# Block loads of the FFN phase: prefetch distance in the sync engine's pipelined steps

A Trainium2 kernel in raw Bass, reviewed for correctness before it was run.

## The reference

~~~python
import numpy as np
import jax
import jax.numpy as jnp
def _softmax(x, axis=-1):
    return jax.nn.softmax(x, axis=axis)
def _gelu(x):
    return jax.nn.gelu(x, approximate=True)
def _silu(x):
    return jax.nn.silu(x)
def _sigmoid(x):
    return jax.nn.sigmoid(x)
def _layernorm(x, axis=-1, eps=1e-05):
    m = jnp.mean(x, axis=axis, keepdims=True)
    v = jnp.var(x, axis=axis, keepdims=True)
    return (x - m) / jnp.sqrt(v + eps)
def _scatter_add(tgt, idx, src, axis=0):
    return tgt.at[idx].add(src)
def _segment_sum(src, seg, n):
    return jax.ops.segment_sum(src, seg, n)
kernel_name = 'mk_seq_preln_d1_jaxref_r8_6539bb'
def setup_inputs(seed: int=0):
    np.random.seed(seed)
    _w = jnp.asarray
    def _L0_attn_setup():
        import jax, jax.numpy as jnp
        import numpy as np
        D_MODEL = 128
        H = 32
        P = 64
        N = 64
        G = 8
        K = 4
        D_INNER = H * P
        CONV_DIM = D_INNER + 2 * G * N
        D_PROJ = 2 * D_INNER + 2 * G * N + H
        GROUP_SIZE = D_INNER // G
        EPS = 1e-05
        def _rmsnorm(x, w):
            var = jnp.mean(jnp.square(x), axis=-1, keepdims=True)
            return x * jax.lax.rsqrt(var + EPS) * w
        def _silu(x):
            return x * jax.nn.sigmoid(x)
        def _mamba_layer(hidden_states, norm_w, in_proj_w, conv_w, conv_b, dt_bias, A_log, D, gate_norm_w, out_proj_w):
            B_, S, _ = hidden_states.shape
            residual = hidden_states
            x = _rmsnorm(hidden_states, norm_w)
            proj = jnp.einsum('bsd,de->bse', x, in_proj_w)
            z = proj[..., :D_INNER]
            xBC = proj[..., D_INNER:D_INNER + CONV_DIM]
            dt_raw = proj[..., D_INNER + CONV_DIM:]
            xc = jnp.swapaxes(xBC, 1, 2)
            xc = jnp.pad(xc, ((0, 0), (0, 0), (K - 1, 0)))
            xc = jax.lax.conv_general_dilated(xc, conv_w[:, None, :], window_strides=(1,), padding='VALID', dimension_numbers=('NCH', 'OIH', 'NCH'), feature_group_count=CONV_DIM)
            xc = xc + conv_b[None, :, None]
            xBC = _silu(jnp.swapaxes(xc, 1, 2))
            xs = xBC[..., :D_INNER].reshape(B_, S, H, P)
            Bg = xBC[..., D_INNER:D_INNER + G * N].reshape(B_, S, G, N)
            Cg = xBC[..., D_INNER + G * N:].reshape(B_, S, G, N)
            Bh = jnp.repeat(Bg, H // G, axis=2)
            Ch = jnp.repeat(Cg, H // G, axis=2)
            dt = jax.nn.softplus(dt_raw + dt_bias)
            A = -jnp.exp(A_log)
            dA = jnp.exp(dt * A)
            def step(h, inp):
                x_t, B_t, C_t, dA_t, dt_t = inp
                h = dA_t[..., None, None] * h + (dt_t[..., None] * x_t)[..., None] * B_t[:, :, None, :]
                y_t = jnp.einsum('bhpn,bhn->bhp', h, C_t)
                return (h, y_t)
            h0 = jnp.zeros((B_, H, P, N), hidden_states.dtype)
            tm = lambda a: jnp.swapaxes(a, 0, 1)
            _, y = jax.lax.scan(step, h0, (tm(xs), tm(Bh), tm(Ch), tm(dA), tm(dt)))
            y = jnp.swapaxes(y, 0, 1)
            y = y + D[None, None, :, None] * xs
            y = y.reshape(B_, S, D_INNER)
            g = y * _silu(z)
            gg = g.reshape(B_, S, G, GROUP_SIZE)
            var = jnp.mean(jnp.square(gg), axis=-1, keepdims=True)
            g = (gg * jax.lax.rsqrt(var + EPS)).reshape(B_, S, D_INNER) * gate_norm_w
            out = jnp.einsum('bsd,de->bse', g, out_proj_w)
            return residual + out
        key = jax.random.key(seed)
        ks = jax.random.split(key, 6)
        B_, S = (1, 256)
        sc = lambda k, shape, s=0.02: jax.random.normal(k, shape, jnp.float32) * s
        return {'hidden_states': jax.random.normal(ks[0], (B_, S, D_MODEL), jnp.float32), 'norm_w': jnp.ones((D_MODEL,), jnp.float32), 'in_proj_w': sc(ks[1], (D_MODEL, D_PROJ)), 'conv_w': sc(ks[2], (CONV_DIM, K), 0.1), 'conv_b': jnp.zeros((CONV_DIM,), jnp.float32), 'dt_bias': sc(ks[3], (H,), 0.5), 'A_log': jnp.log(jnp.arange(1, H + 1, dtype=jnp.float32)), 'D': jnp.ones((H,), jnp.float32), 'gate_norm_w': jnp.ones((D_INNER,), jnp.float32), 'out_proj_w': sc(ks[4], (D_INNER, D_MODEL))}
    _L0_attn_in = _L0_attn_setup()
    def _L0_ffn_setup():
        import jax, jax.numpy as jnp
        import numpy as np
        LN_EPS = 1e-05
        def layer_norm(x, g, b):
            mu = jnp.mean(x, axis=-1, keepdims=True)
            var = jnp.mean(jnp.square(x - mu), axis=-1, keepdims=True)
            return (x - mu) * jax.lax.rsqrt(var + LN_EPS) * g + b
        def ternary_quant(w):
            scale = 1.0 / jnp.clip(jnp.mean(jnp.abs(w)), 1e-05)
            wq = jnp.clip(jnp.round(w * scale), -1.0, 1.0) / scale
            return w + jax.lax.stop_gradient(wq - w)
        key = jax.random.key(seed)
        ks = jax.random.split(key, 3)
        dim, hidden = (128, 512)
        B, S = (8, 128)
        x = jax.random.normal(ks[0], (B, S, dim), dtype=jnp.float32)
        w1 = jax.random.normal(ks[1], (hidden, dim), dtype=jnp.float32) * 0.02
        w2 = jax.random.normal(ks[2], (dim, hidden), dtype=jnp.float32) * 0.02
        return {'x': x, 'ln1_g': jnp.ones((dim,), jnp.float32), 'ln1_b': jnp.zeros((dim,), jnp.float32), 'w1': w1, 'b1': jnp.zeros((hidden,), jnp.float32), 'ln2_g': jnp.ones((hidden,), jnp.float32), 'ln2_b': jnp.zeros((hidden,), jnp.float32), 'w2': w2, 'b2': jnp.zeros((dim,), jnp.float32)}
    _L0_ffn_in = _L0_ffn_setup()
    _d = {'L0_attn_hidden_states': _L0_attn_in['hidden_states'], 'L0_attn_norm_w': _L0_attn_in['norm_w'], 'L0_attn_in_proj_w': _L0_attn_in['in_proj_w'], 'L0_attn_conv_w': _L0_attn_in['conv_w'], 'L0_attn_conv_b': _L0_attn_in['conv_b'], 'L0_attn_dt_bias': _L0_attn_in['dt_bias'], 'L0_attn_A_log': _L0_attn_in['A_log'], 'L0_attn_D': _L0_attn_in['D'], 'L0_attn_gate_norm_w': _L0_attn_in['gate_norm_w'], 'L0_attn_out_proj_w': _L0_attn_in['out_proj_w'], 'L0_ffn_ln1_g': _L0_ffn_in['ln1_g'], 'L0_ffn_ln1_b': _L0_ffn_in['ln1_b'], 'L0_ffn_w1': _L0_ffn_in['w1'], 'L0_ffn_b1': _L0_ffn_in['b1'], 'L0_ffn_ln2_g': _L0_ffn_in['ln2_g'], 'L0_ffn_ln2_b': _L0_ffn_in['ln2_b'], 'L0_ffn_w2': _L0_ffn_in['w2'], 'L0_ffn_b2': _L0_ffn_in['b2']}
    _x0 = _d['L0_attn_hidden_states']
    _d['L0_attn_hidden_states'] = jax.random.normal(jax.random.fold_in(jax.random.key(seed), 1), (8, 512, 128), dtype=_x0.dtype)
    del _x0
    return _d
def reference(L0_attn_hidden_states, L0_attn_norm_w, L0_attn_in_proj_w, L0_attn_conv_w, L0_attn_conv_b, L0_attn_dt_bias, L0_attn_A_log, L0_attn_D, L0_attn_gate_norm_w, L0_attn_out_proj_w, L0_ffn_ln1_g, L0_ffn_ln1_b, L0_ffn_w1, L0_ffn_b1, L0_ffn_ln2_g, L0_ffn_ln2_b, L0_ffn_w2, L0_ffn_b2):
    def _L0_attn_ref(hidden_states, norm_w, in_proj_w, conv_w, conv_b, dt_bias, A_log, D, gate_norm_w, out_proj_w):
        import jax, jax.numpy as jnp
        import numpy as np
        D_MODEL = 128
        H = 32
        P = 64
        N = 64
        G = 8
        K = 4
        D_INNER = H * P
        CONV_DIM = D_INNER + 2 * G * N
        D_PROJ = 2 * D_INNER + 2 * G * N + H
        GROUP_SIZE = D_INNER // G
        EPS = 1e-05
        def _rmsnorm(x, w):
            var = jnp.mean(jnp.square(x), axis=-1, keepdims=True)
            return x * jax.lax.rsqrt(var + EPS) * w
        def _silu(x):
            return x * jax.nn.sigmoid(x)
        def _mamba_layer(hidden_states, norm_w, in_proj_w, conv_w, conv_b, dt_bias, A_log, D, gate_norm_w, out_proj_w):
            B_, S, _ = hidden_states.shape
            residual = hidden_states
            x = _rmsnorm(hidden_states, norm_w)
            proj = jnp.einsum('bsd,de->bse', x, in_proj_w)
            z = proj[..., :D_INNER]
            xBC = proj[..., D_INNER:D_INNER + CONV_DIM]
            dt_raw = proj[..., D_INNER + CONV_DIM:]
            xc = jnp.swapaxes(xBC, 1, 2)
            xc = jnp.pad(xc, ((0, 0), (0, 0), (K - 1, 0)))
            xc = jax.lax.conv_general_dilated(xc, conv_w[:, None, :], window_strides=(1,), padding='VALID', dimension_numbers=('NCH', 'OIH', 'NCH'), feature_group_count=CONV_DIM)
            xc = xc + conv_b[None, :, None]
            xBC = _silu(jnp.swapaxes(xc, 1, 2))
            xs = xBC[..., :D_INNER].reshape(B_, S, H, P)
            Bg = xBC[..., D_INNER:D_INNER + G * N].reshape(B_, S, G, N)
            Cg = xBC[..., D_INNER + G * N:].reshape(B_, S, G, N)
            Bh = jnp.repeat(Bg, H // G, axis=2)
            Ch = jnp.repeat(Cg, H // G, axis=2)
            dt = jax.nn.softplus(dt_raw + dt_bias)
            A = -jnp.exp(A_log)
            dA = jnp.exp(dt * A)
            def step(h, inp):
                x_t, B_t, C_t, dA_t, dt_t = inp
                h = dA_t[..., None, None] * h + (dt_t[..., None] * x_t)[..., None] * B_t[:, :, None, :]
                y_t = jnp.einsum('bhpn,bhn->bhp', h, C_t)
                return (h, y_t)
            h0 = jnp.zeros((B_, H, P, N), hidden_states.dtype)
            tm = lambda a: jnp.swapaxes(a, 0, 1)
            _, y = jax.lax.scan(step, h0, (tm(xs), tm(Bh), tm(Ch), tm(dA), tm(dt)))
            y = jnp.swapaxes(y, 0, 1)
            y = y + D[None, None, :, None] * xs
            y = y.reshape(B_, S, D_INNER)
            g = y * _silu(z)
            gg = g.reshape(B_, S, G, GROUP_SIZE)
            var = jnp.mean(jnp.square(gg), axis=-1, keepdims=True)
            g = (gg * jax.lax.rsqrt(var + EPS)).reshape(B_, S, D_INNER) * gate_norm_w
            out = jnp.einsum('bsd,de->bse', g, out_proj_w)
            return residual + out
        return _mamba_layer(hidden_states, norm_w, in_proj_w, conv_w, conv_b, dt_bias, A_log, D, gate_norm_w, out_proj_w)
    def _L0_ffn_ref(x, ln1_g, ln1_b, w1, b1, ln2_g, ln2_b, w2, b2):
        import jax, jax.numpy as jnp
        import numpy as np
        LN_EPS = 1e-05
        def layer_norm(x, g, b):
            mu = jnp.mean(x, axis=-1, keepdims=True)
            var = jnp.mean(jnp.square(x - mu), axis=-1, keepdims=True)
            return (x - mu) * jax.lax.rsqrt(var + LN_EPS) * g + b
        def ternary_quant(w):
            scale = 1.0 / jnp.clip(jnp.mean(jnp.abs(w)), 1e-05)
            wq = jnp.clip(jnp.round(w * scale), -1.0, 1.0) / scale
            return w + jax.lax.stop_gradient(wq - w)
        h = layer_norm(x, ln1_g, ln1_b)
        h = jnp.einsum('bsd,hd->bsh', h, ternary_quant(w1)) + b1
        h = jax.nn.gelu(h, approximate=False)
        h = layer_norm(h, ln2_g, ln2_b)
        out = jnp.einsum('bsh,dh->bsd', h, ternary_quant(w2)) + b2
        return out
    x = L0_attn_hidden_states
    x = x + _L0_attn_ref(_layernorm(x, axis=-1), L0_attn_norm_w, L0_attn_in_proj_w, L0_attn_conv_w, L0_attn_conv_b, L0_attn_dt_bias, L0_attn_A_log, L0_attn_D, L0_attn_gate_norm_w, L0_attn_out_proj_w)
    x = x + _L0_ffn_ref(_layernorm(x, axis=-1), L0_ffn_ln1_g, L0_ffn_ln1_b, L0_ffn_w1, L0_ffn_b1, L0_ffn_ln2_g, L0_ffn_ln2_b, L0_ffn_w2, L0_ffn_b2)
    return x
_drawn_inputs = setup_inputs
def setup_inputs(seed=0):
    import zlib
    import numpy as np
    out = dict(_drawn_inputs(seed))
    spreads = {'L0_attn_norm_w': (1.0, 0.2),
     'L0_attn_conv_b': (0.0, 0.1),
     'L0_attn_D': (1.0, 0.2),
     'L0_attn_gate_norm_w': (1.0, 0.2),
     'L0_ffn_ln1_g': (1.0, 0.6),
     'L0_ffn_ln1_b': (0.0, 0.647),
     'L0_ffn_b1': (0.0, 0.1),
     'L0_ffn_ln2_g': (1.0, 0.563),
     'L0_ffn_ln2_b': (0.0, 0.606),
     'L0_ffn_b2': (0.0, 0.1)}
    factors = {'L0_attn_dt_bias': 28.228, 'L0_attn_A_log': 64.0}
    for name, (base, spread) in spreads.items():
        noise = np.random.default_rng([zlib.crc32(name.encode()), seed]).standard_normal(out[name].shape)
        drawn = base * np.exp(spread * noise) if base else spread * noise
        out[name] = jnp.asarray(drawn.astype(out[name].dtype))
    for name, factor in factors.items():
        out[name] = (out[name] * factor).astype(out[name].dtype)
    return out
~~~

## The kernel before

This version passed the check below.

Parts that the change does not touch are left out, as marked.

~~~python
from contextlib import ExitStack
import numpy as np
import concourse.bass as bass
from concourse import mybir
F32 = mybir.dt.float32
F32R = mybir.dt.float32r
BF16 = mybir.dt.bfloat16
ALU = mybir.AluOpType
ACT = mybir.ActivationFunctionType
AX_X = mybir.AxisListType.X
P = 128
NB, S, DM = 8, 512, 128
H, HP, G, NS, KW = 32, 64, 8, 64, 4
DI = H * HP
CH = S // P
NCH = NB * CH
UNITS, R = G // 2, 4
SLOTS = UNITS * R
TILES = 10
CONVS = 6
HID = 512
HT = HID // P
EPS = 1e-5
MAGIC = 1.5 * 2.0 ** 23
Z0, X0, B0, C0, DT0 = 0, DI, 2 * DI, 2 * DI + G * NS, 2 * DI + 2 * G * NS
DPROJ = DT0 + H
PLAN = [[2], [3, 4], [0, 1], [5]]
CONV_ORDER = [(q, t) for q in range(UNITS) for r in range(R) for t in PLAN[r]]
NCONV = len(CONV_ORDER)
# ... lines 30 to 38 left out
TAP = tap_numbers()
NTAP = len(TAP)
LAG_SSD, LAG_M, LAG_STATE, LAG_Y, LAG_SUM, LAG_VAR, LAG_FACTOR, LAG_NORM, LAG_OUT = 4, 5, 6, 7, 8, 12, 13, 14, 15
QUANT_SLOT = 7
XN_SLOT = 7
XO_SLOT = LAG_OUT
def back(b, n, lag):
    m = n - lag
    while m < 0:
        b, m = b - 1, m + SLOTS
    if isinstance(b, int) and not 0 <= b < NB:
        return None
    return b, m
def following(b):
    return None if isinstance(b, int) and b + 1 >= NB else b + 1
def misc_plan():
    plan = []
# ... lines 56 to 71 left out
MISC = misc_plan()
PR_ORDER = [(0, 0), (0, 1), (1, 0), (0, 2), (1, 1), (0, 3), (1, 2), (1, 3)]
PIECE = NB * S // 4
ROOT_STEPS = (2, 10)
DT_STEPS = 16
def pr_rest_of(part, piece):
    return PR_ORDER.index((part, piece)) + 1
PROJ = [(4 * q + r, t) for q in range(UNITS) for r in range(R) for t in PLAN[r] + ["z"]]
assert len(PROJ) % 2 == 0
FIRST_BANKS = (0, 4, 1, 5, 6, 7)
# ... lines 82 to 87 left out
def build(nc, hid_in, norm_w, in_w, conv_w, conv_b, dt_bias, a_log, d_skip, gnorm_w, out_w,
          ln1_g, ln1_b, w1, b1, ln2_g, ln2_b, w2, b2, out):
    ctx = ExitStack()
    with ctx:
        def sb(name, shape, dt=F32):
            return ctx.enter_context(nc.sbuf_tensor(name, shape, dt))
        def pb(name, shape, dt=F32):
            return ctx.enter_context(nc.psum_tensor(name, shape, dt))
        def sem(name):
            return ctx.enter_context(nc.semaphore(name))
# ... lines 98 to 126 left out
        xn_dram = nc.dram_tensor("xn_scratch", (P, NCH, DM), F32, kind="Internal").ap()
        res_dram = nc.dram_tensor("residual_scratch", (P, NCH, DM), F32, kind="Internal").ap()
        x1_dram = nc.dram_tensor("x1_scratch", (P, NCH, DM), F32, kind="Internal").ap()
# ... lines 130 to 153 left out
        def xn_of(ring, b):
            return ring[:, bass.ds(b % 2, 1), :].rearrange("p a s -> p (a s)")
        def chan_of(q, t):
            return 0 if t == 0 else 1 + (CONVS - 1) * (q % 2) + t - 1
        bank = [pb(f"bank{i}", [P, S]) for i in range(8)]
        proj_bank, bc_bank, misc_bank, y_bank, out_bank = bank[0:2], bank[2:4], bank[4:6], bank[6], bank[7]
        def tile_bank(b, n, t):
            if isinstance(b, int) and b == 0 and n < R:
                return bank[FIRST_BANKS[CONV_ORDER.index((0, t))]]
            return proj_bank[proj_position(n, t) % 2]
# ... lines 164 to 248 left out
        hbd_done = sem("hbd_done")
        y_ready = sem("y_ready")
        skipped = sem("skipped")
        gated_done = sem("gated_done")
        sq_done = sem("sq_done")
        ssum_step = sem("ssum_step")
        var_ready = sem("var_ready")
        var_copied = sem("var_copied")
        rstd_done = sem("rstd_done")
        rexp_done = sem("rexp_done")
        rbc_ready = sem("rbc_ready")
        rbc_copied = sem("rbc_copied")
        normed = sem("normed")
        out_copied = sem("out_copied")
        xo_ready = sem("xo_ready")
        x1_done = sem("x1_done")
        pr_scan = sem("pr_scan")
        dt_aux = sem("dt_aux")
        out_step = sem("out_step")
        f_loaded = [sem("f_loaded_even"), sem("f_loaded_odd")]
        f_xstats = sem("f_xstats")
        f_xaggr = sem("f_xaggr")
        f_xeps = sem("f_xeps")
        f_xr = sem("f_xr")
        f_xn = sem("f_xn")
        f_xb = sem("f_xb")
        f_t = sem("f_t")
        f_tcopy = sem("f_tcopy")
        f_mm1 = sem("f_mm1")
        f_h = sem("f_h")
        f_gelu = sem("f_gelu")
        f_hstats = sem("f_hstats")
        f_haggr = sem("f_haggr")
        f_heps = sem("f_heps")
        f_hr = sem("f_hr")
        f_nrm = sem("f_nrm")
        f_nt = sem("f_nt")
        f_ntcopy = sem("f_ntcopy")
        f_mm2 = sem("f_mm2")
        f_out = sem("f_out")
        f_stored = sem("f_stored")
        b_load = sem("b_load")
        q_load = sem("q_load")
        q_ones = sem("q_ones")
        q_abs = sem("q_abs")
        q_tot = sem("q_tot")
        q_step = sem("q_step")
        q_t = sem("q_t")
        q_copied = sem("q_copied")
        def after(eng, s, per, b, i):
            if isinstance(b, int) and b * per + i + 1 <= 0:
                return
            eng.wait_ge(s, b * per + (i + 1))
        def raw_t(i):
            return work[:, 1024 * i:1024 * i + 1024].rearrange("p (c d) -> p c d", d=DM)
        qw, qt = conv[:, 0:2, :], conv[:, 2:4, :]
        ones = xn_stage[:, 0, :]
        qs = xn_stage[:, 1, :]
        fx = cbs[:, :, :].rearrange("p a (c d) -> p a c d", d=DM)
        fres = gflat.rearrange("p (c d) -> p c d", d=DM)
        fxn = xdt[:, 0, :].rearrange("p (c d) -> p c d", d=DM)
        fxt = xdt[:, 1, :]
        bias1 = xdt[:, 2, :]
        bias2 = xdt[:, 3, 0:DM]
        fh = gate[:, :, :]
        fge = lm[:, :, :, :].rearrange("p (k a) b s -> p k (a b) s", k=2)
        fnt = cdec[:, :, :]
        fst = sq[:, :]
        bn_x = fst[:, 0:6 * CH].rearrange("p (c k) -> p c k", k=6)
        mv_x = fst[:, 32:32 + 2 * CH].rearrange("p (c k) -> p c k", k=2)
        ve_x, r_x = fst[:, 48:48 + CH], fst[:, 64:64 + CH]
        bn_h = fst[:, 128:128 + 6 * CH].rearrange("p (c k) -> p c k", k=6)
        mv_h = fst[:, 160:160 + 2 * CH].rearrange("p (c k) -> p c k", k=2)
        ve_h, r_h = fst[:, 176:176 + CH], fst[:, 192:192 + CH]
        h_bank = (bank[1], bank[2], bank[6], bank[7])
        def ffn_steps(step, loop):
            for i in range(-1, 2):
                step(i, i % 2, i // 2)
            with loop(1, NB // 2 - 1) as k:
                step(k * 2, 0, k)
                step(k * 2 + 1, 1, k)
            for i in range(NB - 2, NB + 2):
                step(i, i % 2, i // 2)
        def there(i, shift):
            return not isinstance(i, int) or 0 <= i + shift < NB
        def reach(eng, s, value, per, more=0):
            if isinstance(value, int) and value * per + more <= 0:
                return
            eng.wait_ge(s, value * per + more)
        def tile_sources(q):
            found = []
            bsrc = raw_w2[:, P * q:P * q + P]
            csrc = raw_w2[:, G * NS + P * q:G * NS + P * q + P]
            found.append((0, (bsrc, lambda w: w[:, q, 0, :])))
            found.append((1, (csrc, lambda w: w[:, q, 1, :])))
            for t0, at in ((2, X0), (CONVS, Z0)):
                src = raw_w[:, at + 512 * q:at + 512 * q + 512].rearrange("p (a r d) -> p r a d", a=2, r=R)
                found.append((t0, (src, lambda w, t0=t0: w[:, q, t0:t0 + R, :].rearrange("p r (a d) -> p r a d", a=2))))
            return found
        NSMALL = 2 + 2 * UNITS * 4 + 4 + 4
        def misc_position(kind, n, k=0):
            return [j for j, x in enumerate(MISC) if x[0] == n and x[1] == kind][k]
        def misc_of(kind, n, k=0):
            return misc_bank[misc_position(kind, n, k) % 2][:, :]
        block = ctx.enter_context(nc.Block())
        @block.sync
        def _(sp):
            x_v = hid_in.rearrange("b (c p) d -> p (b c) d", p=P)
            for i in range(4):
                sp.dma_start(xg[i], x_v[:, 8 * i:8 * i + 8, :]).then_inc(x_loaded[i], 16)
            with nc.allow_non_contiguous_dma(reason="small parameters"):
                sp.dma_start(nw[:, :], norm_w.rearrange("(p o) -> p o", o=1)).then_inc(w2_loaded, 16)
            sp.dma_start(raw_w2, in_w[:, 4096:DPROJ]).then_inc(w2_loaded, 16)
            sp.dma_start(raw_w, in_w[:, 0:4096]).then_inc(w_loaded, 16)
            with nc.allow_non_contiguous_dma(reason="small parameters"):
                sp.dma_start(dtb[:, :], dt_bias.rearrange("(o h) -> o h", o=1).broadcast_to([P, H])).then_inc(small_loaded, 16)
                sp.dma_start(alog[:, :], a_log.rearrange("(o h) -> o h", o=1).broadcast_to([P, H])).then_inc(small_loaded, 16)
                for a in range(2):
                    half = slice(HP * a, HP * a + HP)
                    for q in range(UNITS):
                        sp.dma_start(cw[half, q, 2:CONVS, :],
                                     conv_w[0:DI].rearrange("(q a r p) k -> q a p r k", q=UNITS, a=2, r=R)[q, a]).then_inc(small_loaded, 16)
                        sp.dma_start(cb_bias[half, q, 2:CONVS],
                                     conv_b[0:DI].rearrange("(q a r p) -> q a p r", q=UNITS, a=2, r=R)[q, a]).then_inc(small_loaded, 16)
                        sp.dma_start(gnw[half, R * q:R * q + R],
                                     gnorm_w.rearrange("(q a r p) -> q a p r", q=UNITS, a=2, r=R)[q, a]).then_inc(small_loaded, 16)
                        sp.dma_start(dskip[half, R * q:R * q + R],
                                     d_skip.rearrange("(q a r) -> q a r", q=UNITS, a=2)[q, a:a + 1].broadcast_to([HP, R])).then_inc(small_loaded, 16)
                for t, at in ((0, DI), (1, DI + G * NS)):
                    sp.dma_start(cw[:, :, t, :], conv_w[at:at + G * NS].rearrange("(q p) k -> p q k", p=P)).then_inc(small_loaded, 16)
                    sp.dma_start(cb_bias[:, :, t], conv_b[at:at + G * NS].rearrange("(q p) -> p q", p=P)).then_inc(small_loaded, 16)
                sp.dma_start(fg1[:, :], ln1_g.rearrange("(p o) -> p o", o=1)).then_inc(small_loaded, 16)
                sp.dma_start(fb1[:, :], ln1_b.rearrange("(p o) -> p o", o=1)).then_inc(small_loaded, 16)
                sp.dma_start(fg2[:, :], ln2_g.rearrange("(t p) -> p t", p=P)).then_inc(small_loaded, 16)
                sp.dma_start(fb2[:, :], ln2_b.rearrange("(t p) -> p t", p=P)).then_inc(small_loaded, 16)
            for a in range(2):
                src = out_w.rearrange("(q a r p) d -> a p q r d", q=UNITS, a=2, r=R)[a]
                for q in range(UNITS):
                    sp.dma_start(w_out[HP * a:HP * a + HP, R * q:R * q + R, :], src[:, q]).then_inc(wo_loaded, 16)
            for i in range(4):
                sp.wait_ge(xn_done, i + 1)
                sp.dma_start(xn_dram[:, 8 * i:8 * i + 8, :], raw_t(i)).then_inc(xn_stored, 16)
            for i in range(4):
                sp.wait_ge(resid, i + 1)
                sp.dma_start(res_dram[:, 8 * i:8 * i + 8, :], xg[i]).then_inc(res_stored, 16)
            sp.wait_ge(res_stored, 64)
            sp.wait_ge(xn_stored, 64)
            def batch(b):
                if following(b) is not None:
                    sp.wait_ge(xnt_ready, b + 1)
                    sp.dma_start(xn_stage[:, :, :], xn_dram[:, bass.ds((b + 1) * CH, CH), :]).then_inc(staged, 16)
                if not (isinstance(b, int) and b == 0):
                    sp.wait_ge(x1_done, b)
                    sp.dma_start(x1_dram[:, bass.ds((b - 1) * CH, CH), :], r_stage[:, :, :]).then_inc(x1_stored, 16)
                    sp.wait_ge(x1_stored, b * 16)
                if not (isinstance(b, int) and b == NB):
                    sp.dma_start(r_stage[:, :, :], res_dram[:, bass.ds(b * CH, CH), :]).then_inc(res_loaded, 16)
            batch(0)
            with sp.Fori(1, NB - 1) as b:
                batch(b)
            batch(NB - 1)
            sp.wait_ge(silu_done, NB * NCONV)
            sp.dma_start(qw[:, 0, :].rearrange("p (t d) -> p t d", d=DM), w1.rearrange("(t p) d -> p t d", p=P)).then_inc(q_load, 16)
            sp.dma_start(qw[:, 1, :], w2).then_inc(q_load, 16)
            batch(NB)
            out_v = out.rearrange("b (c p) d -> b p c d", p=P)
            def store(j):
                sp.wait_ge(f_out, j + 1)
                sp.dma_start(out_v[bass.ds(j, 1)].rearrange("b p c d -> p (b c) d"), fres[:, bass.ds(j * CH, CH), :]).then_inc(f_stored, 16)
            def step(i, par, k):
                if there(i, 1):
                    reach(sp, f_xn, i, CH)
                    sp.dma_start(fx[:, 1 - par, :, :], x1_dram[:, bass.ds((i + 1) * CH, CH), :]).then_inc(f_loaded[1 - par], 16)
                if isinstance(i, int) and i == -1:
                    sp.dma_start(bias1[:, :], b1.rearrange("(o h) -> o h", o=1).broadcast_to([P, HID])).then_inc(b_load, 16)
                if isinstance(i, int) and i == 0:
                    sp.dma_start(bias2[:, :], b2.rearrange("(o h) -> o h", o=1).broadcast_to([P, DM])).then_inc(b_load, 16)
                    sp.dma_start(fres, x1_dram).then_inc(b_load, 16)
                if there(i, -2):
                    store(i - 2)
            ffn_steps(step, sp.Fori)
            sp.wait_ge(f_stored, 16 * NB)
        @block.gpsimd
        def _(gp):
            gp.memset(ident4[:, :], 0.0).then_inc(consts, 1)
            gp.memset(ident_b[:, :], 0.0).then_inc(consts, 1)
            gp.memset(sel[:, :, :], 0.0).then_inc(consts, 1)
            gp.memset(neghalf[:, :], -0.5).then_inc(consts, 1)
            gp.memset(inv_dm[:, :], 1.0 / DM).then_inc(consts, 1)
            gp.memset(eps_c[:, :], EPS).then_inc(consts, 1)
            gp.memset(one_c[:, :], 1.0).then_inc(consts, 1)
            gp.memset(zeros, 0.0).then_inc(consts, 1)
            gp.memset(blockones[:, :], 0.0).then_inc(consts, 1)
            gp.memset(hbd[:, :, :, :], 0.0).then_inc(consts, 1)
            gp.wait_ge(consts, 10)
            gp.affine_select(out=ident_b[:, :], in_=ident_b[:, :], compare_op=ALU.not_equal, fill=1.0, base=0,
                             pattern=[[-1, P]], channel_multiplier=1).then_inc(consts, 1)
            i4 = ident4[:, :].rearrange("p (c i) -> p c i", c=CH)
            gp.affine_select(out=i4, in_=i4, compare_op=ALU.not_equal, fill=1.0, base=0,
                             pattern=[[0, CH], [-1, P]], channel_multiplier=1).then_inc(consts, 1)
            for k in range(3):
                gp.wait_ge(consts, 12 + UNITS * k)
                part = sel[32 * k:32 * k + 32, :, :]
                part = part.rearrange("k (q r) (a c) -> k q r a c", r=R, a=2)
                for q in range(UNITS):
                    gp.affine_select(out=part[:, q], in_=part[:, q], compare_op=ALU.not_equal, fill=1.0, base=-8 * q,
                                     pattern=[[-1, R], [-4, 2], [0, P]], channel_multiplier=1).then_inc(consts, 1)
            for a in range(2):
                gp.wait_ge(consts, 12 + 3 * UNITS + a)
                gp.memset(blockones[HP * a:HP * a + HP, a:a + 1], 1.0).then_inc(consts, 1)
            gp.wait_ge(consts, 26)
            for i in range(4):
                gp.wait_ge(t_done, i + 1)
                gp.tensor_tensor(xg[i], xg[i], xc[i], ALU.add).then_inc(resid, 1)
            n_hi = 0
            for q in range(UNITS):
                for t0, src in tile_sources(q):
                    n_hi += 1
                    gp.wait_ge(whi, n_hi)
                    gp.tensor_tensor(src[1](w_lo), src[0], src[1](w_hi).bitcast(F32), ALU.subtract).then_inc(wlo, 1)
            gp.wait_ge(da_part, 3)
            gp.wait_ge(da_rest, 2)
            gp.memset(da_split[0:1, :], 0.0).then_inc(da_split_done, 1)
            gp.wait_ge(pr_rest, len(PR_ORDER))
            def slot(b, n):
                q, r = divmod(n, R)
                if back(b, n, LAG_NORM) is not None:
                    bb, m = back(b, n, LAG_NORM)
                    v = m // R
                    after(gp, rbc_copied, UNITS, bb, v)
                    after(gp, sq_done, SLOTS, bb, m)
                    gp.tensor_tensor(gated[:, v % 2, m % R, :], gated[:, v % 2, m % R, :], rbs[:, :], ALU.mult).then_inc(normed, 1)
                ssd = back(b, n, LAG_M)
                if ssd is not None:
                    bb, m = ssd
                    mq, mr = divmod(m, R)
                    after(gp, xdt_done, SLOTS, bb, m)
                    after(gp, scanned, 2 * SLOTS, bb, 2 * m + 1)
                    after(gp, s_ready, SLOTS, bb, m - 2)
                    for a in range(2):
                        ldec = (lm[:, mr, a, :].rearrange("p (c i) -> p c i", c=CH)[:, 0:CH - 1, P - 1:P]
                                .broadcast_to([P, CH - 1, HP]))
                        gp.tensor_tensor(xw[:, mr % 2, :, HP * a:HP * a + HP],
                                         xdt[:, mr, :].rearrange("p (c d) -> p c d", c=CH)[:, 0:CH - 1, HP * a:HP * a + HP],
                                         ldec, ALU.mult).then_inc(xw_done, 1)
                    after(gp, cb_copied, 2 * UNITS, bb, 2 * mq + 1)
                    after(gp, xw_done, 2 * SLOTS, bb, 2 * m + 1)
                    gp.tensor_tensor(lm[:, mr, :, :], lm[:, mr, :, :], cbs[:, :, :], ALU.mult).then_inc(m_done, 1)
                yy = back(b, n, LAG_SUM)
                if yy is not None and yy[1] % R > 0:
                    bb, m = yy
                    after(gp, sq_done, SLOTS, bb, m)
                    after(gp, ssum_step, 3 * UNITS, bb, 3 * (m // R) + m % R - 2)
                    gp.tensor_tensor(ssum[:, m // R % 2, :], ssum[:, m // R % 2, :], sq[:, :], ALU.add).then_inc(ssum_step, 1)
                if r == 0 and back(b, n, LAG_VAR) is not None:
                    bb, m = back(b, n, LAG_VAR)
                    v = m // R
                    after(gp, var_copied, UNITS, bb, v)
                    after(gp, rexp_done, UNITS, bb, v - 1)
                    gp.tensor_tensor(rtok[:, :], vtok[:, :], neghalf[:, 0:2 * CH], ALU.pow).then_inc(rstd_done, 1)
            for n in range(SLOTS):
                slot(0, n)
            with gp.Fori(1, NB - 1) as b:
                for n in range(SLOTS):
                    slot(b, n)
            for b in (NB - 1, NB):
                for n in range(SLOTS):
                    slot(b, n)
            gp.wait_ge(xo_ready, NB)
            def step(i, par, k):
                if there(i, 1):
                    reach(gp, f_xaggr, i, CH, 2 * CH)
                    gp.tensor_tensor(ve_x, mv_x[:, :, 1], eps_c[:, 0:CH], ALU.add).then_inc(f_xeps, 1)
                    reach(gp, f_xeps, i, 1, 2)
                    reach(gp, f_xn, i, CH, CH)
                    gp.tensor_tensor(r_x, ve_x, neghalf[:, 0:CH], ALU.pow).then_inc(f_xr, 1)
                if there(i, -1):
                    reach(gp, f_haggr, i, CH)
                    gp.tensor_tensor(ve_h, mv_h[:, :, 1], eps_c[:, 0:CH], ALU.add).then_inc(f_heps, 1)
                    reach(gp, f_heps, i, 1)
                    reach(gp, f_nrm, i, CH, -CH)
                    gp.tensor_tensor(r_h, ve_h, neghalf[:, 0:CH], ALU.pow).then_inc(f_hr, 1)
                if isinstance(i, int) and i == 0:
                    gp.wait_ge(b_load, 48)
                    gp.tensor_tensor(fres, fres, bias2[:, :].unsqueeze(1).broadcast_to([P, NCH, DM]), ALU.add).then_inc(f_xb, 1)
            ffn_steps(step, gp.Fori)
        @block.scalar
        def _(act):
            for i in range(4):
                act.wait_ge(cent, i + 1)
                act.activation(raw_t(i), xc[i], ACT.Square).then_inc(sqd, 1)
            for k in range(2):
                act.wait_ge(rstep_v, ROOT_STEPS[k])
                act.activation(root, var_eps, ACT.Sqrt).then_inc(rstep_a, 1)
            for b in range(NB):
                if b == 1:
                    act.wait_ge(w2_loaded, 32)
                    act.activation(raw_w2, raw_w2, ACT.Copy, scale=nw[:, :]).then_inc(w_norm, 1)
                act.wait_ge(xn_t, b + 1)
                if b >= 2:
                    act.wait_ge(dt_mm, b - 1)
                act.activation(xn_cm[b % 2][:, :], bank[b % 2][:, :], ACT.Copy).then_inc(xn_copied, 1)
            act.wait_ge(xnt_ready, 1)
            act.activation(xn_hi[:, 0, :], bank[6][:, :], ACT.Copy).then_inc(hi_done, 1)
            act.wait_ge(dt_raw, 2)
            act.activation(wk[1], wk[0], ACT.Abs).then_inc(raw_parts, 1)
            act.wait_ge(raw_parts, 1)
            act.activation(wk[1], wk[1], ACT.Exp, scale=-1.0).then_inc(dtstep_a, 1)
            act.wait_ge(dt_aux, 2)
            act.activation(aexp[:, :, :], aexp[:, :, :], ACT.Exp).then_inc(dtstep_a, 1)
            act.wait_ge(w_loaded, 16)
            act.activation(raw_w, raw_w, ACT.Copy, scale=nw[:, :]).then_inc(w_norm, 1)
            act.wait_ge(w_norm, 2)
            for q in range(UNITS):
                for t0, src in tile_sources(q):
                    act.activation(src[1](w_hi), src[0], ACT.Copy).then_inc(whi, 1)
            act.wait_ge(wo_loaded, 16 * 2 * UNITS)
            act.wait_ge(small_loaded, NSMALL * 16)
            for k in range(SLOTS):
                act.activation(w_out[:, k, :], w_out[:, k, :], ACT.Copy, scale=gnw[:, k:k + 1]).then_inc(wo_scaled, 1)
            act.wait_ge(dtstep_v, DT_STEPS)
            act.activation(wk[4], wk[4], ACT.Exp, scale=-1.0).then_inc(dtstep_a, 1)
            act.wait_ge(dtstep_a, 3)
            act.wait_ge(xn_stored, 64)
            parts = da_split.rearrange("p (c k h) -> p c k h", k=3, h=H)
            def da_copy(k):
                act.wait_ge(da_rest, k)
                act.activation(parts[:, :, k, :], (wk[4], wk[2], wk[3])[k].rearrange("p (c h) -> p c h", h=H), ACT.Copy).then_inc(da_part, 1)
            def pr_copies(high, mid):
                if high is not None:
                    act.wait_ge(pr_scan, (high + 1) * 2 * CH)
                    act.activation(pr_parts[0:H, PIECE * high:PIECE * (high + 1)], prod[:, PIECE * high:PIECE * (high + 1)], ACT.Copy).then_inc(pr_high, 1)
                if mid is not None:
                    act.wait_ge(pr_rest, pr_rest_of(0, mid))
                    tok = slice(PIECE * mid, PIECE * (mid + 1))
                    act.activation(pr_parts[H:2 * H, tok], prod_rest[:, tok], ACT.Copy).then_inc(pr_mid, 1)
                    act.wait_ge(pr_mid, mid + 1)
                    act.activation(prod[:, tok], pr_parts[H:2 * H, tok], ACT.Copy).then_inc(pr_back, 1)
            def da_rows(i):
                act.wait_ge(da_t, i + 1)
                act.activation(da_parts[:, S * i:S * i + S], bank[6 + i % 2][0:96, 0:S // 2].bitcast(BF16), ACT.Copy).then_inc(da_copied, 1)
            da_copy(0)
            pr_copies(0, None)
# ... lines 592 to 597 left out
            def slot(b, n):
                q, r = divmod(n, R)
                real = not (isinstance(b, int) and b == NB)
                st = back(b, n, LAG_STATE + 1)
                if st is not None:
# ... lines 603 to 707 left out
            for k in range(2):
                act.wait_ge(q_t, k + 1)
                act.activation((w1t, w2t)[k][:, :], bank[k][:, :], ACT.Copy).then_inc(q_copied, 1)
            def step(i, par, k):
                if there(i, 0):
                    for c in range(CH):
                        reach(act, f_h, i, CH, c + 1)
                        reach(act, f_nt, i, HT, -HT)
                        act.activation(fge[:, par, c, :], fh[:, c, :], ACT.Gelu).then_inc(f_gelu, 1)
                if there(i, 1):
                    reach(act, f_t, i, 1, 2)
                    reach(act, f_mm1, i, CH, CH)
                    act.activation(fxt, bank[0][:, :], ACT.Identity, scale=fg1[:, :], bias=fb1[:, :]).then_inc(f_tcopy, 1)
                if there(i, -1):
                    for t in range(HT):
                        reach(act, f_nt, i, HT, t + 1 - HT)
# ... lines 724 to 729 left out
        def _(dve):
            V = nc.vector
# ... lines 732 to 843 left out
            def slot(b, n):
                q, r = divmod(n, R)
                real = not (isinstance(b, int) and b == NB)
                ssd, state, yy = back(b, n, LAG_SSD), back(b, n, LAG_STATE), back(b, n, LAG_Y)
                def scans():
# ... lines 849 to 854 left out
                def x_times_dt():
                    bb, m = ssd
                    mq, mr = divmod(m, R)
                    after(dve, xt_ready, SLOTS, bb, m)
                    dt_b = (dt_all[:, bass.ds(bb * CH, CH), 8 * mq + mr:8 * mq + mr + 5:4]
                            .unsqueeze(3).broadcast_to([P, CH, 2, HP]))
                    V.tensor_tensor(xdt[:, mr, :].rearrange("p (c a d) -> p c a d", c=CH, a=2),
# ... lines 862 to 983 left out
            dve.wait_ge(xo_ready, NB)
            def step(i, par, k):
                def last_aggr(mv, bn, s):
                    V.bn_aggr(mv[:, CH - 1, :], bn[:, CH - 1, :]).then_inc(s, 1)
                if there(i, 1):
                    for c in range(CH):
                        if c == 0:
                            reach(dve, f_loaded[1 - par], k + par, 16, 16)
                            reach(dve, f_xn, i, CH, CH)
                        else:
                            reach(dve, f_xstats, i, CH, CH + c)
                        V.bn_stats(bn_x[:, c, :], fx[:, 1 - par, c, :]).then_inc(f_xstats, 1)
                        if c > 0:
                            V.bn_aggr(mv_x[:, c - 1, :], bn_x[:, c - 1, :]).then_inc(f_xaggr, 1)
                    reach(dve, f_xstats, i, CH, 2 * CH)
                    if not there(i, 0):
                        last_aggr(mv_x, bn_x, f_xaggr)
                if there(i, 0):
                    for c in range(CH):
                        reach(dve, f_mm1, i, CH, c + 1)
                        reach(dve, f_gelu, i, CH, c + 1 - CH)
                        if isinstance(i, int) and i == 0:
                            dve.wait_ge(b_load, 16)
                        V.tensor_tensor(fh[:, c, :], h_bank[c][:, :], bias1[:, :], ALU.add).then_inc(f_h, 1)
                        if c == 0 and there(i, 1):
                            last_aggr(mv_x, bn_x, f_xaggr)
                if there(i, -1):
                    for c in range(CH):
                        reach(dve, f_gelu, i, CH, c + 1 - CH)
                        reach(dve, f_hstats, i, CH, c - CH)
                        if c == 0:
                            reach(dve, f_nrm, i, CH, -CH)
                        V.bn_stats(bn_h[:, c, :], fge[:, 1 - par, c, :]).then_inc(f_hstats, 1)
                        if c > 0:
                            V.bn_aggr(mv_h[:, c - 1, :], bn_h[:, c - 1, :]).then_inc(f_haggr, 1)
                    reach(dve, f_hstats, i, CH)
                if there(i, 1):
                    reach(dve, f_xr, i, 1, 2)
                    reach(dve, f_t, i, 1, 1)
                    for c in range(CH):
                        V.tensor_scalar(fxn[:, c, :], fx[:, 1 - par, c, :], mv_x[:, c, 0:1], r_x[:, c:c + 1],
                                        ALU.subtract, ALU.mult).then_inc(f_xn, 1)
                        if c == 0 and there(i, -1):
                            last_aggr(mv_h, bn_h, f_haggr)
                elif there(i, -1):
                    last_aggr(mv_h, bn_h, f_haggr)
                if there(i, -2):
                    reach(dve, f_mm2, i, 1, -1)
                    dve.wait_ge(f_xb, 1)
                    place = fres[:, bass.ds((i - 2) * CH, CH), :]
                    V.tensor_tensor(place, bank[5][:, :].rearrange("p (c d) -> p c d", d=DM), place, ALU.add).then_inc(f_out, 1)
                if there(i, -1):
                    reach(dve, f_hr, i, 1)
                    for c in range(CH):
                        V.tensor_scalar(fge[:, 1 - par, c, :], fge[:, 1 - par, c, :], mv_h[:, c, 0:1], r_h[:, c:c + 1],
                                        ALU.subtract, ALU.mult).then_inc(f_nrm, 1)
            ffn_steps(step, dve.Fori)
        @block.tensor
        def _(pe):
            MM, TR = nc.tensor.matmul, nc.tensor.transpose
# ... lines 1044 to 1077 left out
            def misc_free(b, n, kind, k=0):
                at = misc_position(kind, n, k)
                bb = b
                while True:
                    at -= 2
                    if at < 0:
                        at, bb = at + len(MISC), bb - 1
                        if isinstance(bb, int) and bb < 0:
                            return
                    pn, pkind, lag, pk = MISC[at]
# ... lines 1088 to 1108 left out
            def proj_free(b, i):
                bb = b
                while True:
                    i -= 2
                    if i < 0:
                        i, bb = i + len(PROJ), bb - 1
                        if isinstance(bb, int) and bb < 0:
                            return
                    pn, pt = PROJ[i]
# ... lines 1118 to 1124 left out
            def project(b, n, t, who):
                q = n // R
                bb, m = who
                if isinstance(b, int) and b == 0 and n < R:
                    out_b = tile_bank(b, n, t)[:, :]
                else:
# ... lines 1131 to 1140 left out
            def spread(bb, m, k):
# ... lines 1142 to 1145 left out
                else:
                    after(pe, cdec_done, SLOTS, bb, pm)
                if isinstance(bb, int) and (bb, m, k) == (0, 0, 0):
                    pe.wait_ge(pr_rest, len(PR_ORDER))
                first = (0, P, HP)[k]
                MM(bc_bank[i % 2][:, :], sel[:, m, first:first + P], (pr_parts if k == 2 else da_parts)[:, bass.ds(bb * S, S)],
                   start=True, stop=True).then_inc(bc_ready, 1)
            def slot(b, n):
                q, r = divmod(n, R)
                real = not (isinstance(b, int) and b == NB)
                ssd = back(b, n, LAG_SSD)
                if isinstance(b, int) and (b, n) == (0, R):
                    pe.wait_ge(tap, NTAP // UNITS)
                if ssd is not None:
# ... lines 1160 to 1286 left out
            pe.wait_ge(q_copied, 2)
            def step(i, par, k):
                if there(i, -2):
                    reach(pe, f_ntcopy, i, HT, -HT)
                    reach(pe, f_out, i, 1, -2)
# ... lines 1292 to 1295 left out
                    last.then_inc(f_mm2, 1)
                if there(i, 1):
                    reach(pe, f_xn, i, CH, 2 * CH)
                    reach(pe, f_tcopy, i, 1, 1)
                    for c in range(CH):
# ... lines 1301 to 1303 left out
                    for c in range(CH):
                        reach(pe, f_h, i, CH, c + 1)
                        MM(h_bank[c][:, :], fxt[:, P * c:P * c + P], w1t[:, :], start=True, stop=True).then_inc(f_mm1, 1)
                if there(i, -1):
                    for t in range(HT):
                        reach(pe, f_nrm, i, CH)
                        reach(pe, f_ntcopy, i, HT, t - 1 - HT)
                        for c in range(CH):
                            last = TR(bank[3 + t % 2][:, P * c:P * c + P], fge[:, 1 - par, c, P * t:P * t + P], ident)
                        last.then_inc(f_nt, 1)
            ffn_steps(step, pe.Fori)
_INS = ["L0_attn_hidden_states", "L0_attn_norm_w", "L0_attn_in_proj_w", "L0_attn_conv_w", "L0_attn_conv_b",
# ... lines 1316 to 1318 left out
def kernel(**inputs):
# ... lines 1320 to 1324 left out
    for name in _INS:
        a = _np.ascontiguousarray(inputs[name])
        arrays[f"in_{name}"] = a
        args.append(nc.dram_tensor(f"in_{name}", a.shape, mybir.dt.from_np(a.dtype), kind="ExternalInput").ap())
    out = nc.dram_tensor("out_tokens", (NB, S, DM), F32, kind="ExternalOutput").ap()
# ... lines 1330 to 1333 left out
~~~

## The change

The FFN phase streams eight x1 blocks from DRAM through the two halves of `fx`. The change issues the loads of blocks 1 to 7 one step earlier. Blocks 0 and 1 are both requested at step -1, and step i then requests block i+2 into the half that block i has just left. The `f_xn` wait moves up by one block to match, so that the DMA latency is hidden behind a full step of compute.

~~~diff
--- before.py
+++ after.py
@@ -415,11 +415,13 @@
             def store(j):
                 sp.wait_ge(f_out, j + 1)
                 sp.dma_start(out_v[bass.ds(j, 1)].rearrange("b p c d -> p (b c) d"), fres[:, bass.ds(j * CH, CH), :]).then_inc(f_stored, 16)
             def step(i, par, k):
-                if there(i, 1):
-                    reach(sp, f_xn, i, CH)
-                    sp.dma_start(fx[:, 1 - par, :, :], x1_dram[:, bass.ds((i + 1) * CH, CH), :]).then_inc(f_loaded[1 - par], 16)
+                if isinstance(i, int) and i == -1:
+                    sp.dma_start(fx[:, 0, :, :], x1_dram[:, 0:CH, :]).then_inc(f_loaded[0], 16)
+                if there(i, 2):
+                    reach(sp, f_xn, i, CH, CH)
+                    sp.dma_start(fx[:, par, :, :], x1_dram[:, bass.ds((i + 2) * CH, CH), :]).then_inc(f_loaded[par], 16)
                 if isinstance(i, int) and i == -1:
                     sp.dma_start(bias1[:, :], b1.rearrange("(o h) -> o h", o=1).broadcast_to([P, HID])).then_inc(b_load, 16)
                 if isinstance(i, int) and i == 0:
                     sp.dma_start(bias2[:, :], b2.rearrange("(o h) -> o h", o=1).broadcast_to([P, DM])).then_inc(b_load, 16)
~~~

## The check

The check is the build for the chip, then a run in the instruction-level simulator with its race detector on. The run must end, and the outputs must be finite and agree with the reference within bounds. The ways it can end:

A. it passes
B. a data race: two accesses to the same memory (SBUF, PSUM or DRAM) that nothing orders, a PSUM bank conflict among them
C. a semaphore race: a wait that different increments can meet, or an increment or clear that is not ordered with a wait and can change what the wait sees
D. deadlock or hang: instructions wait on each other for ever, whether the build finds the cycle, the simulator stops, or the run times out
E. NaN or inf turns up in an output or on the way
F. wrong values: finite, but they differ from the reference by more than the check allows
G. a read of memory that was never written or still holds another tile's data, or an access out of bounds
H. the build refuses the kernel: no space, an operand or instruction that the hardware rules do not allow, or a check of the builder such as low-precision accumulation
I. the chip stops the program with an error

## The review, before the run

Only the sync engine's `step` changes. The doubtful points are reuse of `fx`, the counts on `f_loaded`, a possible cycle through SP, and ordering that the old placement gave by accident.

**Block to half.** Step -1 has `par` 1. It loads block 0 into `fx[:, 0]` explicitly and block 1 into `fx[:, par]`, which is half 1. Step i loads block i+2 into half `par`, and i+2 has the parity of i. DVE at step i reads block i+1 from `fx[:, 1 - par]`. These agree.

**Coverage.** `Fori(1, NB // 2 - 1)` runs k = 1 and 2, so i = 2 to 5. The loads are 0 and 1 at step -1, 2 at step 0, 3 at step 1, and 4 to 7 in the loop. At i = 6, `there(6, 2)` is false. Eight blocks are each loaded once, and no index passes 7.

**Counts.** DVE waits `reach(dve, f_loaded[1 - par], k + par, 16, 16)`.
- i = -1 asks even >= 16.
- i = 0 asks odd >= 16.
- i = 1 asks even >= 32.
- i = 5 asks even >= 64.
- i = 6 asks odd >= 64.

Each half receives four loads, 64 in all, in that order.

**Reuse of a half.** Block i+2 overwrites block i. SP waits `reach(sp, f_xn, i, CH, CH)`, so f_xn >= 4(i+1). DVE increments `f_xn` four times per block, so this covers all four `tensor_scalar` reads of block i. The `bn_stats` reads come earlier, closed by `reach(dve, f_xstats, i, CH, 2 * CH)`. At i = -1 the value is 0 and there is no wait, which is right for the first load of half 1.

**Two DMAs on one semaphore.** Block 2's load is issued after f_xn >= 4, which follows DVE's wait on even >= 16. Two loads of one parity are therefore never in flight together. The even and odd loads have separate semaphores.

**First use of half 1.** `fx` is a view of `cbs`. In the old code SP reached block 1's load at step 0 with no wait after step -1, because `reach` returned at 0. The ordering against the Mamba phase is unchanged: `batch(NB)` waits for x1_done and then for x1_stored >= 128. That second wait also covers the DRAM read of blocks 0 and 1.

**Deadlock.** At step 0 SP now waits f_xn >= 4 before it issues `bias2` and `fres`.
- DVE's step -1 needs only block 0, GpSimd's first `f_xr` and its own counts.
- GpSimd's `b_load` wait for 48 stands at the end of its step 0, after `r_x`.
- DVE's wait for 16 needs bias1, issued at step -1.
- DVE's step i needs the load from SP step i-1. That load waits on DVE step i-2, and the store before it (SP step i-2, block i-4) also waits on DVE step i-2. No cycle appears.

**Ordering lost.** The old load for DVE step i followed SP's store wait on f_out >= i-2; the new one follows f_out >= i-3. The f_xn bound it carries, 4i, is the same as before. DVE waits on `f_xn`, `f_hstats` and `f_nrm` itself before it reuses `bn_x` and `bn_h`. PE waits on `f_out` for bank 5. Each store waits on its own `f_out`. In the code shown, nothing needs the lost edge.

**b_load.** DVE's wait for 16 while three DMAs share the semaphore is the place that deserves the least trust. The DMA page of the Trainium skill warns that later DMAs can fill such a count. The passing version issued all three with no wait between them. This version delays bias2 and fres until f_xn >= 4, so the exposure can only shrink.

**Shapes and numerics.** `fx[:, par, :, :]` and `x1_dram[:, 0:CH, :]` are both [128, 4, 128] in F32. The dynamic offset has the same form as before. No arithmetic changes.

Chances: A 95%, B 1.5%, C 1.5%, D 1%, E 0.2%, F 0.3%, G 0.2%, H 0.2%, I 0.1%.

Forecast: A.

## The result

The version failed with a semaphore race.

~~~text
SemaphoreRace: DVE (I-5349) waits for semaphore $211 b_load >= 16, which can be met by SP (I-179) (incremented it to 16) and also by SP (I-183) (incremented it to 48): on hardware the wait may pass after either.
~~~

## The repair

A later version passed the same check. Against the failing version:

~~~diff
--- before.py
+++ after.py
@@ -281,18 +281,19 @@
         f_haggr = sem("f_haggr")
         f_heps = sem("f_heps")
         f_hr = sem("f_hr")
         f_nrm = sem("f_nrm")
         f_nt = sem("f_nt")
         f_ntcopy = sem("f_ntcopy")
         f_mm2 = sem("f_mm2")
         f_out = sem("f_out")
         f_stored = sem("f_stored")
+        b1_load = sem("b1_load")
         b_load = sem("b_load")
         q_load = sem("q_load")
         q_ones = sem("q_ones")
         q_abs = sem("q_abs")
         q_tot = sem("q_tot")
         q_step = sem("q_step")
         q_t = sem("q_t")
         q_copied = sem("q_copied")
         def after(eng, s, per, b, i):
@@ -416,19 +417,19 @@
                 sp.wait_ge(f_out, j + 1)
                 sp.dma_start(out_v[bass.ds(j, 1)].rearrange("b p c d -> p (b c) d"), fres[:, bass.ds(j * CH, CH), :]).then_inc(f_stored, 16)
             def step(i, par, k):
                 if isinstance(i, int) and i == -1:
                     sp.dma_start(fx[:, 0, :, :], x1_dram[:, 0:CH, :]).then_inc(f_loaded[0], 16)
                 if there(i, 2):
                     reach(sp, f_xn, i, CH, CH)
                     sp.dma_start(fx[:, par, :, :], x1_dram[:, bass.ds((i + 2) * CH, CH), :]).then_inc(f_loaded[par], 16)
                 if isinstance(i, int) and i == -1:
-                    sp.dma_start(bias1[:, :], b1.rearrange("(o h) -> o h", o=1).broadcast_to([P, HID])).then_inc(b_load, 16)
+                    sp.dma_start(bias1[:, :], b1.rearrange("(o h) -> o h", o=1).broadcast_to([P, HID])).then_inc(b1_load, 16)
                 if isinstance(i, int) and i == 0:
                     sp.dma_start(bias2[:, :], b2.rearrange("(o h) -> o h", o=1).broadcast_to([P, DM])).then_inc(b_load, 16)
                     sp.dma_start(fres, x1_dram).then_inc(b_load, 16)
                 if there(i, -2):
                     store(i - 2)
             ffn_steps(step, sp.Fori)
             sp.wait_ge(f_stored, 16 * NB)
         @block.gpsimd
         def _(gp):
@@ -525,19 +526,19 @@
                     reach(gp, f_xn, i, CH, CH)
                     gp.tensor_tensor(r_x, ve_x, neghalf[:, 0:CH], ALU.pow).then_inc(f_xr, 1)
                 if there(i, -1):
                     reach(gp, f_haggr, i, CH)
                     gp.tensor_tensor(ve_h, mv_h[:, :, 1], eps_c[:, 0:CH], ALU.add).then_inc(f_heps, 1)
                     reach(gp, f_heps, i, 1)
                     reach(gp, f_nrm, i, CH, -CH)
                     gp.tensor_tensor(r_h, ve_h, neghalf[:, 0:CH], ALU.pow).then_inc(f_hr, 1)
                 if isinstance(i, int) and i == 0:
-                    gp.wait_ge(b_load, 48)
+                    gp.wait_ge(b_load, 32)
                     gp.tensor_tensor(fres, fres, bias2[:, :].unsqueeze(1).broadcast_to([P, NCH, DM]), ALU.add).then_inc(f_xb, 1)
             ffn_steps(step, gp.Fori)
         @block.scalar
         def _(act):
             for i in range(4):
                 act.wait_ge(cent, i + 1)
                 act.activation(raw_t(i), xc[i], ACT.Square).then_inc(sqd, 1)
             for k in range(2):
                 act.wait_ge(rstep_v, ROOT_STEPS[k])
@@ -999,19 +1000,19 @@
                             V.bn_aggr(mv_x[:, c - 1, :], bn_x[:, c - 1, :]).then_inc(f_xaggr, 1)
                     reach(dve, f_xstats, i, CH, 2 * CH)
                     if not there(i, 0):
                         last_aggr(mv_x, bn_x, f_xaggr)
                 if there(i, 0):
                     for c in range(CH):
                         reach(dve, f_mm1, i, CH, c + 1)
                         reach(dve, f_gelu, i, CH, c + 1 - CH)
                         if isinstance(i, int) and i == 0:
-                            dve.wait_ge(b_load, 16)
+                            dve.wait_ge(b1_load, 16)
                         V.tensor_tensor(fh[:, c, :], h_bank[c][:, :], bias1[:, :], ALU.add).then_inc(f_h, 1)
                         if c == 0 and there(i, 1):
                             last_aggr(mv_x, bn_x, f_xaggr)
                 if there(i, -1):
                     for c in range(CH):
                         reach(dve, f_gelu, i, CH, c + 1 - CH)
                         reach(dve, f_hstats, i, CH, c - CH)
                         if c == 0:
                             reach(dve, f_nrm, i, CH, -CH)
~~~

## Which parts matter

Each of these was run through the same check:

- only the part of the repair at lines 290 to 290 (from `b_load = sem("b_load")`) of the failing version: failed with a semaphore race, as before
- only the part of the repair at lines 534 to 534 (from `gp.wait_ge(b_load, 48)`) of the failing version: failed with a semaphore race, as before
- the repair without its part at lines 425 to 425 (from `sp.dma_start(bias1[:, :], b1.rearrange("(o h) -> o h", o=1).broadcast_`) of the failing version: deadlocked ("DeadlockException: Deadlock detected! / simulate(): machine quiescent with 12 timeline(s) still parked — deadlock: /   core 0 I-1202: parked on SemWait { wait: SyncWait { sync_type: semaphore, id: 191, ant_name: Some("f_xaggr"), wait_mode: sem_ge_imm, wait_value: Some(8), wait_reg: None }, receive_overhead_ns: 35 }")
- the repair without its part at lines 534 to 534 (from `gp.wait_ge(b_load, 48)`) of the failing version: deadlocked ("DeadlockException: Deadlock detected! / simulate(): machine quiescent with 7 timeline(s) still parked — deadlock: /   core 0 I-1207: parked on SemWait { wait: SyncWait { sync_type: semaphore, id: 212, ant_name: Some("b_load"), wait_mode: sem_ge_imm, wait_value: Some(48), wait_reg: None }, receive_overhead_ns: 35 }")
- the repair without its part at lines 1008 to 1008 (from `dve.wait_ge(b_load, 16)`) of the failing version: failed with a semaphore race, as before

## Why

Three DMAs increment one semaphore. At step -1 SP issues bias1 with `.then_inc(b_load, 16)`. At step 0 it issues `bias2` and `fres`, each with the same increment, for a total of 48.

DVE asks for the first 16 only, at step 0: `dve.wait_ge(b_load, 16)`. It does so before the add that reads `bias1`. A count of 16 or more does not say which DMA supplied it. Nothing makes SP hold `bias2` and `fres` until DVE has passed this wait. Their only new gate is `reach(sp, f_xn, i, CH, CH)`, which at step 0 is f_xn >= 4. DVE meets that with the four `tensor_scalar` of its own step -1, earlier in its program than the `b_load` wait. So the later increments may come before or after the wait, and the tool names one that reached 16 and one that reached 48. The increment to 16 fits bias1, the first issued. Whether the one to 48 is `bias2` or `fres` is not shown.

The old kernel had the same three increments and the same wait, and it passed. The change moved two things.

- The old SP order was block 0, bias1, block 1, bias2, fres. The new order is block 0, block 1, bias1, the f_xn wait, block 2, bias2, fres. DVE's step 0 waits on `f_loaded[1 - par]` for block 1 before it reaches the `b_load` wait. In the old order that load was issued after bias1; now it is issued before it. If the checker counts issue order on one queue as ordering, the old wait was already met by bias1 when DVE arrived, and the new one need not be.
- `bias2` and `fres` now start only after f_xn >= 4, so they may land nearer to DVE's wait.

No run separates these two, so why the old version was accepted stays open. Issuing bias1 ahead of the block 1 load would test the first; not run.

The repair gives bias1 its own semaphore. With `.then_inc(b1_load, 16)` and `dve.wait_ge(b1_load, 16)`, only one DMA can meet DVE's wait. `b_load` then totals 32 and GpSimd waits for all 32, so both of its DMAs are needed. This is a cure, since each wait on these two semaphores now needs every increment its semaphore gets.

The runs of parts agree.

- The new semaphore line alone, or GpSimd's 32 alone, leaves the race. The first only declares a name for the others to use.
- Without the bias1 line, nothing increments `b1_load`. DVE's step -1 gives four `f_xaggr` and step 0 three more. The eighth is `last_aggr` after the first `fh` add, behind DVE's `b1_load` wait. GpSimd's step 0 needs f_xaggr >= 8, the wait in the message.
- Without the GpSimd line, GpSimd asks for 48 where only 32 arrive. That line is count bookkeeping made necessary by the move.
- Without the DVE line, DVE still asks `b_load` for 16 of what is now 32, from two DMAs that do not load `bias1`. The race remains.

The repaired version keeps the changed `fx` loads as they are. Their targets and `f_loaded` counts are not at fault; only their place relative to the bias1 DMA and the new wait may matter.

## On a chip

It could do harm: the Trainium skill's DMA page says that when DMAs in flight share one semaphore, a later one's per-engine increments can fill the count before an earlier one has fully landed, so DVE could add stale `bias1` values. Here bias1 would have to be still in flight after the four `tensor_scalar` of block 0, which makes the window small. No chip run is shown. In the old version DVE had first waited for the block 1 load, issued after bias1 on the same queue; by the same page a semaphore increment lands only after every earlier write of its DMA engine, so that wait would have covered bias1 if the load ran on all 16 engines.

## The review in hindsight

The review named the right place, "DVE's wait for 16 while three DMAs share the semaphore", and then chose A.

"The passing version issued all three with no wait between them" is true of the old code. The step that went wrong was the inference from it, "so the exposure can only shrink". It took the earlier pass as a sign that the shared semaphore was acceptable and treated the question as one of overlap. What had to be asked is which increments can meet 16. The code answers that: there are three increments of 16, and no line holds the last two back until DVE has passed its wait. The new f_xn >= 4 gate is satisfied by DVE's step -1, so it does not.

"Ordering lost" examined the store edge and the f_xn bound that the loads carry. It did not list SP's issue order before and after. That list shows the block 1 load moving from behind bias1 to in front of it, while DVE waits for that load earlier in the same step than it waits on `b_load`. The checks of halves, `f_loaded` counts and cycles found no fault, and the result names none there.

## What to carry to other kernels

When a semaphore is shared by several DMAs and a wait asks for less than the full total, check what holds the later increments back until that wait has passed. Where nothing does, give the DMA that is waited for on its own a semaphore of its own, and when one is split off, change the producer, its waiter and every remaining total together; leaving one out gave a deadlock or the race again. When DMA issues are moved, write out the engine's issue order before and after and recheck every partial wait, including on semaphores whose own lines did not change. A pass before the change does not show that a partial wait is sound.
